# A change to a kernel

A Trainium2 kernel in raw Bass. Each change is traced through the code before it is run; then its result is given, and at the end why.

## The inputs

The reference program's inputs, by name, type and shape:

~~~text
L0_attn_x: float32 [16, 256, 128]
L0_attn_Wq: float32 [128, 128]
L0_attn_Wk: float32 [128, 128]
L0_attn_Wv: float32 [128, 128]
L0_attn_Wo: float32 [128, 128]
L0_attn_bo: float32 [128]
L0_ffn_weight_q: int8 [128, 128]
L0_ffn_weight_scale: float32 [128]
L0_ffn_bias: float32 [128]
L1_attn_Wq: float32 [128, 128]
L1_attn_bq: float32 [128]
L1_attn_Wk: float32 [128, 128]
L1_attn_bk: float32 [128]
L1_attn_Wv: float32 [128, 128]
L1_attn_bv: float32 [128]
L1_attn_W0: float32 [128, 128]
L1_attn_b0: float32 [128]
L1_ffn_W1: float32 [512, 128]
L1_ffn_b1: float32 [512]
L1_ffn_W2: float32 [128, 512]
L1_ffn_b2: float32 [128]
L2_attn_Wq: float32 [128, 128]
L2_attn_bq: float32 [128]
L2_attn_Wk: float32 [128, 128]
L2_attn_bk: float32 [128]
L2_attn_Wv: float32 [128, 128]
L2_attn_bv: float32 [128]
L2_attn_Wo: float32 [128, 128]
L2_attn_bo: float32 [128]
L2_ffn_Wg: float32 [128, 32]
L2_ffn_W1: float32 [32, 128, 64]
L2_ffn_W2: float32 [32, 64, 128]
L2_ffn_W3: float32 [32, 128, 64]
L2_ffn_Ws1: float32 [128, 128]
L2_ffn_Ws2: float32 [128, 128]
L2_ffn_Ws3: float32 [128, 128]
L3_attn_Wq: float32 [128, 1024]
L3_attn_bq: float32 [1024]
L3_attn_Wk: float32 [128, 1024]
L3_attn_bk: float32 [1024]
L3_attn_Wv: float32 [128, 1024]
L3_attn_bv: float32 [1024]
L3_attn_Wo: float32 [1024, 128]
L3_attn_bo: float32 [128]
L3_attn_gamma: float32 [64]
L3_attn_beta: float32 [64]
L3_ffn_norm_g: float32 [128]
L3_ffn_norm_b: float32 [128]
L3_ffn_slot_g: float32 [128]
L3_ffn_slot_b: float32 [128]
L3_ffn_scale: float32 [1]
L3_ffn_slot_embeds: float32 [16, 64, 128]
L3_ffn_Wg: float32 [16, 128, 256]
L3_ffn_bg: float32 [16, 256]
L3_ffn_Wu: float32 [16, 128, 256]
L3_ffn_bu: float32 [16, 256]
L3_ffn_Wd: float32 [16, 256, 128]
L3_ffn_bd: float32 [16, 128]
~~~

## The kernel

This version passes the check below. Parts that the changes do not touch are left out, as marked.

~~~python
from contextlib import ExitStack
import numpy as np
import concourse.bass as bass
from concourse import mybir
F32 = mybir.dt.float32
F32R = mybir.dt.float32r
BF16 = mybir.dt.bfloat16
I8 = mybir.dt.int8
U32 = mybir.dt.uint32
ALU = mybir.AluOpType
ACT = mybir.ActivationFunctionType
AX = mybir.AxisListType
P = 128
D = 128
B, N = 16, 256
# ... lines 16 to 85 left out
        self.ps = nc.alloc_psum_tensor("psum", [P, 8, BANK], F32)
# ... lines 87 to 111 left out
def norm_tiles(c, name, src, dst, n, dstT=None, affine=None, groups=4, biases=(), landed=None, bias_landed=None, gate=None):
    nc = c.nc
    pe, act, dve, pool = nc.tensor, nc.scalar, nc.vector, nc.gpsimd
    with ExitStack() as ctx:
# ... lines 116 to 151 left out
        def act_program():
            nc.scalar.preload_act_table_set("natural_log_exp_and_others")
            def root(i):
                w = slice(i * g, i * g + g)
                act.wait_ge(*varied(i))
                c.act_own(act.activation(rs[:, w], v[:, w], ACT.Ln))
                act.activation(rs[:, w], rs[:, w], ACT.Exp, scale=-0.5).then_inc(rooted.sem, 1)
            for i in range(groups + 1):
                if i < groups:
                    root(i)
# ... lines 162 to 255 left out
class NormBetween:
# ... lines 257 to 265 left out
    def statistics(self, n):
        c, dve = self.c, self.c.nc.vector
        dve.wait_ge(*self.complete(n))
        for t in range(TB):
            ins = dve.bn_stats(self.stats[:, t, :], self.x[:, n * TB + t, :])
        c.dve_own(ins)
        for t in range(TB):
            ins = dve.bn_aggr(self.mv[:, t, :], self.stats[:, t, :])
        c.dve_own(ins)
        dve.tensor_scalar(self.v[:, :], self.mv[:, :, 1], 1.0, 1e-5, ALU.mult, ALU.add).then_inc(self.varied.sem, 1)
    def root(self, n):
        c, act = self.c, self.c.nc.scalar
        act.wait_ge(*self.varied(n))
        c.act_own(act.activation(self.rs[:, :], self.v[:, :], ACT.Ln))
        act.activation(self.rs[:, :], self.rs[:, :], ACT.Exp, scale=-0.5).then_inc(self.rooted.sem, 1)
# ... lines 281 to 309 left out
    def move(self, n, bank):
        act = self.c.nc.scalar
        act.wait_ge(*self.turned(n))
        act.copy(self.xnT[:, n * N:(n + 1) * N], bank[:, 0:N]).then_inc(self.moved.sem, 1)
def attention8(c, x, xnT, tiles, ready, layers, beside, between, midway):
# ... lines 315 to 317 left out
    O, OT, M = c.banks[6][:, 0:N], c.banks[6][:, N:2 * N], c.banks[7]
    S = lambda p, e: c.banks[2 * (p % 2) + e]
    PT = lambda e: c.banks[4 + e]
    GQ, ROW = GQ8, ROW8
    PB = H8 // 2
    NP = NB8 * PB
# ... lines 324 to 336 left out
    scored = c.steps("scored", NP)
    weighed, summed, backed, settled = (c.steps(k, NP // 2) for k in ("weighed", "summed", "backed", "settled"))
    maxed, exped, turned = (c.steps(k, 2 * NP) for k in ("maxed", "exped", "turned"))
    even, odd = c.steps("even_moved", NP), c.steps("odd_moved", NP)
    out_turned, out_moved, through, added = (c.steps(k, NB8) for k in ("out_turned", "out_moved", "through_wo", "added"))
    between.complete = added
    def pe_program():
        for signal in ready:
            pe.wait_ge(*signal)
        def project(b, j):
            k, w = "qk"[j], layer(b)[0]
            if j and 5 <= b < B + 5:
                pe.wait_ge(*between.moved(b - 5))
# ... lines 350 to 357 left out
            if b >= B and j == 0:
                pe.wait_ge(*between.moved(b - B))
            pe.matmul(M[:, 0:N], w[k], xnT[:, tokens(b)], start=True, stop=True)
            pe.matmul(M[:, N:2 * N], w[k + "r"], xnT[:, tokens(b)],
                      start=True, stop=True).then_inc(projected.sem, 1)
        def project_v(b):
# ... lines 364 to 369 left out
            for t in range(TB):
                mm = pe.matmul(M[:, t * P:(t + 1) * P], xnT[:, tokens(b, t)], layer(b)[0]["v"], start=True, stop=True)
            mm.then_inc(projected_v.sem, 1)
        def turn_out(b):
            if b + 2 < NB8:
                pe.wait_ge(*v_ready(TB * (b + 3) - 1))
            else:
                pe.wait_ge(*added(b - 1))
            pe.wait_ge(*settled((b + 1) * PB // 2 - 1))
            for t in range(TB):
                mm = pe.transpose(M[:, t * P:(t + 1) * P], o[b % 2][:, t, :], c.ident)
            mm.then_inc(out_turned.sem, 1)
        def through_wo(b):
            pe.wait_ge(*out_moved(b))
            for t in range(TB):
                mm = pe.matmul(M[:, t * P:(t + 1) * P], oT[b % 2][:, t * P:(t + 1) * P], layer(b)[0]["o"], start=True, stop=True)
            mm.then_inc(through.sem, 1)
        def scores(p):
            b, j = divmod(p, PB)
            if j == 0:
                pe.wait_ge(*laid(2 * b + 1))
            causal = layer(b)[3]
            if p == 0:
                pe.wait_ge(*beside.scaled.all())
            if p >= 2:
                pe.wait_ge(*exped(2 * (p - 2) + 1))
            for t in range(TB):
                for e in range(2):
                    h = 2 * j + e
                    rows = slice(ROW * (h % 4), ROW * (h % 4) + ROW)
                    mm = pe.matmul(S(p, e)[:, t * N:(t + 1) * N], q[b % 2][rows, h // 4, t * P:(t + 1) * P],
                                   ks[b % 2][rows, h // 4, :], start=(t == 0 or not causal), stop=not causal,
                                   skip_group_check=causal)
            if causal:
                for e in range(2):
                    pe.matmul(S(p, e)[:, 0:N], c.mask400, c.future0, start=False, stop=True, skip_group_check=True)
                    mm = pe.matmul(S(p, e)[:, N + P:2 * N], c.mask400, c.future1, start=False, stop=True,
                                   skip_group_check=True)
            mm.then_inc(scored.sem, 1)
        def turn(p, e):
            pe.wait_ge(*exped(2 * p + e))
            if p:
                pe.wait_ge(*(even, odd)[e](p - 1))
            for kt in range(TB):
                for t in range(TB):
                    mm = pe.transpose(PT(e)[:, kt * N + t * P:kt * N + (t + 1) * P],
                                      Pr[:, p % 3, e, t, kt * P:(kt + 1) * P], c.ident)
            mm.then_inc(turned.sem, 1)
        def weigh(i):
            b, j = divmod(i, PB // 2)
            if j == 0:
                pe.wait_ge(*v_ready(TB * b + TB - 1))
            if i:
                pe.wait_ge(*settled(i - 1))
            pe.wait_ge(*even(2 * i + 1))
            pe.wait_ge(*odd(2 * i + 1))
            for kt in range(TB):
                for r in range(4):
                    h, p = 4 * j + r, 2 * i + r // 2
                    mm = pe.matmul(O[ROW * r:ROW * (r + 1), :], vz[b % 2][:, kt, h * ROW:(h + 1) * ROW],
                                   PTs[p % 4][:, r % 2, kt, :], start=(kt == 0), stop=(kt == TB - 1))
            mm.then_inc(weighed.sem, 1)
        def turn_back(i):
            pe.wait_ge(*summed(i))
            for t in range(TB):
                mm = pe.transpose(OT[:, t * P:(t + 1) * P], sums[i % 2][:, t * P:(t + 1) * P], c.ident)
            mm.then_inc(backed.sem, 1)
        for j in range(steps):
            if j < 2:
                project(0, j)
            elif j == 2:
                project_v(0)
            elif j < 5:
                project(1, j - 3)
            beside.pe_step(j)
        for p in range(NP + 7):
            b, j = divmod(p, PB)
            if p < NP:
                scores(p)
            if 2 <= p < NP + 2:
# ... lines 450 to 459 stand in the diff
                pe.wait_ge(*turned_q(2 * (b + 2)))
                between.turn(b - 3, M)
            elif j == 4 and b + 1 < NB8:
                project_v(b + 1)
            elif j == 5 and b:
# ... lines 465 to 470 stand in the diff
            dve.wait_ge(*projected(2 * b + j))
            if b or j:
                dve.wait_ge(*rotated(2 * b + j - 1))
            cos, sin = layer(b)[1][k]
            dve.scalar_tensor_tensor(out=t1[:, :], in0=M[:, 0:N], scalar=bias_of(b, k), in1=cos,
                                     op0=ALU.add, op1=ALU.mult)
            dve.scalar_tensor_tensor(out=t2[:, :], in0=M[:, N:2 * N], scalar=bias_of(b, k + "r"), in1=sin,
                                     op0=ALU.add, op1=ALU.mult).then_inc(turned_q.sem, 1)
        def lay_v(b, t):
            dve.wait_ge(*projected_v(b))
            if b >= 2:
                dve.wait_ge(*weighed((b - 1) * PB // 2 - 1))
            out = vz[b % 2][:, t, :].rearrange("p (h c) -> p h c", c=ROW)[:, :, 0:HD8]
            src = M[:, t * P:(t + 1) * P].rearrange("p (h d) -> p h d", d=HD8)
            bias = layer(b)[2]
            if bias is not None:
                dve.tensor_tensor(out, src, bias["v"].rearrange("p (h d) -> p h d", d=HD8), ALU.add).then_inc(v_ready.sem, 1)
            else:
                dve.tensor_copy(out, src).then_inc(v_ready.sem, 1)
        def maxima(p, e):
            if e == 0:
                dve.wait_ge(*scored(p))
            if p >= 4:
                dve.wait_ge(*exped(2 * (p - 4) + e))
            dve.tensor_reduce(nm[:, p % 4, e, :], S(p, e).rearrange("p (t n) -> p t n", t=TB), AX.X, ALU.max,
                              negate=True).then_inc(maxed.sem, 1)
        def settle(i):
            b, j = divmod(i, PB // 2)
            dve.wait_ge(*backed(i))
            if b >= 2:
                dve.wait_ge(*out_turned(b - 2))
            src = OT.rearrange("p (t r c) -> p t r c", t=TB, c=ROW)
            c.dve_own(dve.reciprocal(rinv[:, :, :], src[:, :, :, HD8]))
            out = o[b % 2][:, :, j * ROW:(j + 1) * ROW].rearrange("p t (r d) -> p t r d", d=HD8)
            dve.tensor_tensor(out, src[:, :, :, 0:HD8], rinv[:, :, :].unsqueeze(3).to_broadcast((P, TB, 4, HD8)),
                              ALU.mult).then_inc(settled.sem, 1)
        def move_odd(p):
            dve.wait_ge(*turned(2 * p + 1))
            if p >= 4:
                dve.wait_ge(*weighed((p - 4) // 2))
            dve.tensor_copy(PTs[p % 4][:, 1, :, :], PT(1).rearrange("p (k n) -> p k n", k=TB)).then_inc(odd.sem, 1)
        def add(b):
            dve.wait_ge(*through(b))
            if b >= B:
                dve.wait_ge(*between.biased(b - B))
            xs = x[:, b % B * TB:(b % B + 1) * TB, :]
            dve.tensor_tensor(xs, xs, M[:, 0:N].rearrange("p (t d) -> p t d", d=D), ALU.add).then_inc(added.sem, 1)
        for signal in ready:
            dve.wait_ge(*signal)
        for j in range(steps):
            if j in (0, 1):
                rope_turn(0, j)
            elif j == 2:
                lay_v(0, 0)
                lay_v(0, 1)
            elif j in (3, 4):
                rope_turn(1, j - 3)
            beside.dve_step(j)
        for p in range(NP + 8):
            b, j = divmod(p, PB)
            if p % 2 == 0 and 6 <= p < NP + 6:
                settle((p - 6) // 2)
# ... lines 533 to 550 stand in the diff
            act.wait_ge(*maxed(2 * p + e))
            if p >= 3:
                act.wait_ge(*turned(2 * (p - 3) + e))
            for t in range(TB):
                ins = act.activation(Pr[:, p % 3, e, t, :], S(p, e)[:, t * N:(t + 1) * N], ACT.Exp,
                                     bias=nm[:, p % 4, e, t:t + 1])
            ins.then_inc(exped.sem, 1)
        def move_even(p):
            act.wait_ge(*turned(2 * p))
            if p >= 4:
                act.wait_ge(*weighed((p - 4) // 2))
            act.copy(PTs[p % 4][:, 0, :, :], PT(0).rearrange("p (k n) -> p k n", k=TB)).then_inc(even.sem, 1)
        def copy_sums(i):
            act.wait_ge(*weighed(i))
            if i >= 2:
                act.wait_ge(*backed(i - 2))
            act.copy(sums[i % 2][:, :], O).then_inc(summed.sem, 1)
        def copy_out(b):
            act.wait_ge(*out_turned(b))
            if b >= 2:
                act.wait_ge(*through(b - 2))
            act.copy(oT[b % 2][:, :], M[:, 0:N]).then_inc(out_moved.sem, 1)
        for j in range(steps):
# ... lines 574 to 593 stand in the diff
            pool.wait_ge(*turned_q(2 * b + j))
            if b or j:
                pool.wait_ge(*parted(2 * b + j - 1))
            if b >= 2:
                pool.wait_ge(*away[j](32 * (b - 1) - 1))
            hi, lo = part_hi[j][:, b % 2, :], part_lo[j][:, b % 2, :]
            pool.tensor_tensor(rot[:, :], t1[:, :], t2[:, :], ALU.add).then_inc(rotated.sem, 1)
            pool.wait_ge(*rotated(2 * b + j))
            c.pool_own(pool.tensor_copy(hi, rot[:, :]))
            pool.tensor_tensor(lo, rot[:, :], hi.bitcast(F32), ALU.subtract).then_inc(parted.sem, 1)
        def lay(b, j):
            pool.wait_ge(*landed[j](32 * (b + 1) - 1))
            if b >= 2:
                pool.wait_ge(*scored((b - 1) * PB - 1))
            pool.tensor_copy((q, ks)[j][b % 2][:, :, :], spreads[j][:, :, :]).then_inc(laid.sem, 1)
        for j in range(steps):
            if j in (0, 1):
                part(0, j)
            elif j in (3, 4):
                part(1, j - 3)
            if j in (4, 5):
                lay(0, j - 4)
            beside.pool_step(j)
        for b in range(1, NB8):
            if b + 1 < NB8:
                for j in range(2):
                    part(b + 1, j)
            if 4 <= b < B + 4:
                between.add_bias(b - 4)
            for j in range(2):
                lay(b, j)
    def sp_program():
        wide = GQ * N
        for b in range(NB8):
            if b == B:
                midway()
            for j in range(2):
                box = tiles.spilled[2 * j + b % 2]
                sp.wait_ge(*parted(2 * b + j))
                if b >= 2:
                    sp.wait_ge(*landed[j](32 * (b - 1) - 1))
                for n, half in enumerate((part_hi[j][:, b % 2, :], part_lo[j][:, b % 2, :])):
                    dst = bass.AP(tensor=box, offset=n * wide, ap=[[N, GQ], [2 * wide, ROW], [1, N]])
                    sp.dma_start(dst, half.bitcast(F32)).then_inc(away[j].sem, 16)
                sp.wait_ge(*away[j](32 * (b + 1) - 1))
                if b:
                    sp.wait_ge(*laid(2 * (b - 1) + j))
                for n in range(2):
                    if j == 0:
                        src = bass.AP(tensor=box, offset=n * wide, ap=[[2 * wide, ROW], [0, 2], [1, wide]])
                        dst = bass.AP(tensor=spreads[j], offset=n * wide, ap=[[2 * wide, 2 * ROW], [1, wide]])
                    else:
                        src = bass.AP(tensor=box, offset=0, ap=[[wide, 2 * ROW], [1, wide]])
                        dst = bass.AP(tensor=spreads[j], offset=n * wide, ap=[[2 * wide, 2 * ROW], [1, wide]])
                    sp.dma_start(dst, src).then_inc(landed[j].sem, 16)
    pe_program()
    dve_program()
    act_program()
    pool_program()
    sp_program()
    c.meet(added, laid, weighed, out_moved, *beside.ends, *between.ends)
class Int8:
    G, ROUND = 4, 12582912.0
    NG = NT // 4
    steps = NG + 2
    def __init__(self, c, sb, x, xn, wq8, wscale):
        self.c, self.x, self.xn, self.wq8, self.wscale = c, x, xn, wq8, wscale
        G, NG = self.G, self.NG
        self.wf, self.wT = sb("wf", [P, D]), sb("wT", [P, D], BF16)
        self.amax, self.xs, self.xi, self.shift = sb("amax", [P, NT]), sb("xscale", [P, NT]), sb("xinv", [P, NT]), sb("shift", [P, 2])
        self.xq = [sb(f"xq{i}", [P, G, D]) for i in range(2)]
        self.xqT = [sb(f"xqT{i}", [P, G, P], BF16) for i in range(2)]
        self.ys = [sb(f"y{i}", [P, G, D]) for i in range(2)]
        self.w_cast, self.w_turned, self.w_kept = (c.steps(f"int8_{k}", 1) for k in ("cast", "wT", "kept"))
        self.inverted = c.steps("int8_inverted", 1)
        self.spun, self.rounded, self.turned, self.moved = (c.steps(f"int8_{k}", NG) for k in ("spun", "rounded", "turned", "moved"))
        self.made, self.scaled, self.added = (c.steps(f"int8_{k}", NG) for k in ("made", "scaled", "added"))
        self.ends = (self.made, self.added)
    def dve_first(self):
        c, dve = self.c, self.c.nc.vector
# ... lines 674 to 824 left out
def chunk_attention(c, name, x, xnT, w, bcol, bv, own1, block, router):
# ... lines 826 to 831 left out
    with ExitStack() as ctx:
# ... lines 833 to 840 left out
        S, TR, X, Y, M = c.banks[0:2], c.banks[2], c.banks[3], c.banks[4], dict(zip("qkv", c.banks[5:8]))
# ... lines 842 to 845 left out
        through, added = c.steps("through", B), c.steps("added", B)
        def pe_program():
            def project(ch):
                for j, kk in enumerate("qk"):
                    if ch:
                        pe.wait_ge(*qk_moved(2 * (ch - 1) + j))
                    pe.matmul(M[kk], w[kk], xnT[:, ch * CH:(ch + 1) * CH], start=True, stop=True).then_inc(projected.sem, 1)
                if ch:
                    pe.wait_ge(*v_moved(ch - 1))
                for t in range(CH // P):
                    mm = pe.matmul(M["v"][:, t * P:(t + 1) * P], xnT[:, ch * CH + t * P:ch * CH + (t + 1) * P],
# ... lines 857 to 904 left out
        def act_program():
            def keep(ch):
                for j, kk in enumerate("qk"):
# ... lines 908 to 910 left out
                    act.activation((q, k)[j][ch % 2][:, :], M[kk], ACT.Identity, bias=bcol[kk]).then_inc(qk_moved.sem, 1)
# ... lines 912 to 932 left out
        def dve_program():
            def keep(ch):
# ... lines 935 to 937 left out
                dve.tensor_tensor(V[ch % 4][:, :, :], M["v"].rearrange("p (t d) -> p t d", d=D), per_tile(bv, CH // P),
# ... lines 939 to 997 left out
        self.chosen, self.before, self.ones = sb("chosen", [P, NT * NE2], BF16), sb("before", [P, P], BF16), sb("ones", [P, P], BF16)
# ... lines 999 to 1254 left out
def slot_dispatch(c, half, xl, xlT, seT, affine, slots, Ex, Dn, nm, z, zi):
# ... lines 1256 to 1259 left out
    L, TR, X = c.banks[0:3], c.banks[3:5], c.banks[5:7]
    scored, maxed, exped = (c.steps(f"{k}", n) for k in ("scored", "maxed", "exped"))
# ... lines 1262 to 1413 left out
    scored, maxed, exped, turned = (c.steps(f"{k}", n) for k in ("scored", "maxed", "exped", "turned"))
# ... lines 1415 to 1506 left out
def final_norms(c, x, xl, xnT, xlT, se, seT, bgu, bgT, buT, cols, sc, bias, landed):
# ... lines 1508 to 1513 left out
    with ExitStack() as ctx:
# ... lines 1515 to 1522 left out
        bank = lambda i, second, q: c.banks[4 * (i % 2) + 2 * second + q]
# ... lines 1524 to 1533 left out
        def dve_program():
            def statistics(i):
                w = span(i)
                if i == NG:
                    dve.wait_ge(*landed)
                for k in range(g):
                    ins = dve.bn_stats(stats[:, i * g + k, :], source(i)[:, k, :])
                c.dve_own(ins)
                for k in range(i * g, i * g + g):
                    ins = dve.bn_aggr(mv[:, k, :], stats[:, k, :])
                c.dve_own(ins)
                dve.tensor_scalar(v[:, w], mv[:, w, 1], 1.0, EPS, ALU.mult, ALU.add).then_inc(varied.sem, 1)
# ... lines 1546 to 1564 left out
            for i in range(NG + 2):
                if i <= NG:
                    statistics(i)
# ... lines 1568 to 1574 left out
        def act_program():
            nc.scalar.preload_act_table_set("natural_log_exp_and_others")
            def root(dst, src, w, before, after):
                act.wait_ge(*before)
                c.act_own(act.activation(dst[:, w], src[:, w], ACT.Ln))
                act.activation(dst[:, w], dst[:, w], ACT.Exp, scale=-0.5).then_inc(after.sem, 1)
# ... lines 1581 to 1587 left out
            def move(i):
                act.wait_ge(*turned(i))
                if i == NG:
                    act.wait_ge(*scaled(0))
                for q in range(2):
                    b = bank(i, 0, q)
                    if i < NG:
                        ins = act.copy(xnT[:, (2 * i + q) * CH:(2 * i + q + 1) * CH], b)
                    else:
                        ins = act.activation(seT[:, q * CH:(q + 1) * CH], b, ACT.Identity, bias=BS, scale=GS)
                ins.then_inc(moved.sem, 1)
# ... lines 1599 to 1606 left out
            for i in range(NG + 3):
                if i <= NG:
                    root(rs, v, span(i), varied(i), rooted)
                if 1 <= i <= NG:
                    root(r2, v2, span(i - 1), varied2(i - 1), rooted2)
                if 2 <= i <= NG + 1:
                    scale_hat(i - 2)
                    move(i - 2)
                if 3 <= i:
                    move2(i - 3)
            move(NG)
# ... lines 1618 to 1695 left out
def iterated_attention(c, name, x, xnT, weights, brow, gamma, beta, store):
    nc = c.nc
    pe, act, dve, pool = nc.tensor, nc.scalar, nc.vector, nc.gpsimd
    O, M = c.banks[6][:, 0:N], c.banks[7]
    S = lambda p, e: c.banks[2 * (p % 2) + e]
# ... lines 1701 to 1706 left out
    with ExitStack() as ctx:
# ... lines 1708 to 1740 left out
        maxed, exped, normed, turned = (c.steps(k, 2 * NPS) for k in ("maxed", "exped", "normed", "turned"))
# ... lines 1742 to 1747 left out
        def pe_program():
            def product(u, n):
# ... lines 1750 to 1765 left out
                pe.matmul(M, xhi[:, toks], whi[k][:, cols], start=True, stop=False)
                pe.matmul(M, xhi[:, toks], wlo[k][:, cols], start=False, stop=False)
                pe.matmul(M, xlo[:, toks], whi[k][:, cols], start=False, stop=True).then_inc(produced.sem, 1)
            def turn_p(u, n):
# ... lines 1770 to 1778 left out
                for j in range(GP):
                    mm = pe.transpose(M[:, j * P:(j + 1) * P], wks[n // 2][:, n % 2, j * P:(j + 1) * P], c.ident)
# ... lines 1781 to 1816 left out
            def weigh(p):
                u, s, hp = place(p)
                if s == 0 and hp == 0:
                    pe.wait_ge(*biased(6 * u + 5))
                pe.wait_ge(*even(p))
                pe.wait_ge(*odd(p))
                if p:
                    pe.wait_ge(*pair_low(p - 1))
                for kt in range(TB):
                    for e in range(2):
                        h = 2 * hp + e
                        mm = pe.matmul(O[half(e), :], V[u % 2][:, kt, h * HD3:(h + 1) * HD3],
                                       PTs[p % 2][:, e, kt, :], start=(kt == 0), stop=(kt == TB - 1))
                mm.then_inc(weighed.sem, 1)
            def out_product(u, s):
# ... lines 1832 to 1847 left out
                for hp in range(GP):
                    for n_, (m, part) in enumerate(((qh, 0), (qh, 1), (ql, 0))):
                        mm = pe.matmul(M[:, 0:N], wo[:, u % 2 * GP + hp, part, :], m[n][:, hp, :],
# ... lines 1851 to 1856 left out
            for p in range(NPS + 4):
                u, j = divmod(p, ROUNDS)
                if 3 <= p < NPS + 3:
                    weigh(p - 3)
# ... lines 1861 to 1874 left out
            pe.matmul(M[:, 0:STEPS - 1], c.ones, tot, start=True, stop=True).then_inc(all_summed.sem, 1)
# ... lines 1876 to 1886 left out
        def act_program():
            def root(u, n):
                act.wait_ge(*varied(2 * u + n))
                if u or n:
                    act.wait_ge(*scaled(4 * u + 2 * n - 1))
                c.act_own(act.activation(rs[:, :, :], v_[:, :, :], ACT.Ln))
                act.activation(rs[:, :, :], rs[:, :, :], ACT.Exp, scale=-0.5).then_inc(rooted.sem, 1)
            def lay(u, n):
# ... lines 1895 to 1902 left out
                src = M.rearrange("p (j n) -> p j n", n=P)
# ... lines 1904 to 1947 left out
            root(0, 0)
            root(0, 1)
# ... lines 1950 to 1954 left out
            for p in range(NPS + 3):
# ... lines 1956 to 1973 left out
                if u + 1 < NU and j in (2, 6):
                    root(u + 1, j // 6)
        def dve_program():
            own = c.dve_own
            def add_bias(u, n):
# ... lines 1979 to 1985 left out
                dve.tensor_tensor(dst, M, brow["kqv"[n // 2]][:, g * GW:(g + 1) * GW], ALU.add).then_inc(biased.sem, 1)
# ... lines 1987 to 2021 left out
            def maxima(p, e):
                if e == 0:
                    dve.wait_ge(*scored(p))
                if p >= 4:
                    dve.wait_ge(*exped(2 * (p - 4) + e))
                dve.tensor_reduce(nm[:, p % 4, e, :], S(p, e).rearrange("p (t n) -> p t n", t=TB), AX.X, ALU.max,
                                  negate=True).then_inc(maxed.sem, 1)
# ... lines 2029 to 2043 left out
            def step_end(u, s):
# ... lines 2045 to 2047 left out
                if g == 0:
                    dve.tensor_copy(dst, M[:, 0:N]).then_inc(y_kept.sem, 1)
                else:
                    dve.wait_ge(*y_kept(STEPS * (u - 1) + s))
                    dve.tensor_tensor(dst, dst, M[:, 0:N], ALU.add).then_inc(y_kept.sem, 1)
# ... lines 2053 to 2070 left out
            for p in range(NPS + 5):
                u, j = divmod(p, ROUNDS)
                if 1 <= p < NPS + 1:
                    maxima(p - 1, 0)
                    maxima(p - 1, 1)
# ... lines 2076 to 2091 left out
            own(dve.tensor_scalar(flag[:, :], M[:, 0:STEPS - 1], 1e-8, None, ALU.is_lt))
# ... lines 2093 to 2180 left out
def program(nc, a, const, out):
    c = Core(nc)
    pe, act, dve, pool = nc.tensor, nc.scalar, nc.vector, nc.gpsimd
    with ExitStack() as ctx:
# ... lines 2185 to 2240 left out
        with ExitStack() as first:
# ... lines 2242 to 2260 left out
            between = NormBetween(c, lambda k, s: first.enter_context(nc.sbuf_tensor(f"between_{k}", s, F32)), x, xnT,
                                  rows["L1_attn_b0"][:, :])
            experts_in = []
            attention8(c, x, xnT, t8, (*ready, masks.all()), [(weights0, turns[0], None, True), (weights1, turns[1], bias1, False)],
                       int8, between, lambda: experts_in.extend(c.load("experts", *pairs)))
# ... lines 2266 to 2336 left out
~~~

## The check

Each version is built for the chip and then run in the instruction-level simulator with its race detector on. The run must end, and the outputs must be finite and agree with the reference within bounds. A version can fail by a data race, a semaphore race, a deadlock, NaN or inf, wrong values, a read of memory that it has not written, or a refusal by the build. The simulator fills memory that was never written with NaN and refuses most reads of bytes that still belong to an earlier tile.

## Change 1, to the kernel above

~~~diff
--- before.py
+++ after.py
@@ -450,10 +450,6 @@
                 turn(p - 2, 0)
             if 2 <= p < NP + 2:
                 turn(p - 2, 1)
-            if p % 2 == 0 and 4 <= p < NP + 4:
-                weigh((p - 4) // 2)
-            if p % 2 and 5 <= p < NP + 5:
-                turn_back((p - 5) // 2)
             if j in (0, 2) and b + 2 < NB8:
                 project(b + 2, j // 2)
             elif j == 1 and 3 <= b < B + 3:
@@ -465,6 +461,10 @@
                 turn_out(b - 1)
             elif j == 6 and b:
                 through_wo(b - 1)
+            if p % 2 == 0 and 4 <= p < NP + 4:
+                weigh((p - 4) // 2)
+            if p % 2 and 5 <= p < NP + 5:
+                turn_back((p - 5) // 2)
     def dve_program():
         def rope_turn(b, j):
             k = "qk"[j]
@@ -533,18 +533,19 @@
             if j == 7 and b:
                 add(b - 1)
             if p < NP:
+                maxima(p, 1)
+            if p < NP:
                 maxima(p, 0)
-                maxima(p, 1)
             if 2 <= p < NP + 2:
                 move_odd(p - 2)
+            if 2 <= b < B + 2 and j == 2:
+                between.statistics(b - 2)
             if j in (0, 2) and b + 2 < NB8:
                 rope_turn(b + 2, j // 2)
             elif j == 4 and b + 1 < NB8:
                 lay_v(b + 1, 0)
                 lay_v(b + 1, 1)
-            if 2 <= b < B + 2 and j == 1:
-                between.statistics(b - 2)
-            elif 2 <= b < B + 2 and j == 3:
+            if 2 <= b < B + 2 and j == 6:
                 between.refine(b - 2)
     def act_program():
         def exps(p, e):
@@ -574,20 +575,21 @@
             beside.act_step(j)
         for p in range(NP + 7):
             b, j = divmod(p, PB)
+            if j == 6 and b:
+                copy_out(b - 1)
             if p % 2 and 5 <= p < NP + 5:
                 copy_sums((p - 5) // 2)
-            if j == 6 and b:
-                copy_out(b - 1)
+            if j == 2 and 3 <= b < B + 3:
+                between.move(b - 3, M)
+            if 2 <= b < B + 2 and j == 4:
+                between.root(b - 2)
             if 2 <= p < NP + 2:
                 move_even(p - 2)
-            if j == 2 and 3 <= b < B + 3:
-                between.move(b - 3, M)
             if p < NP:
                 exps(p, 0)
+            if p < NP:
                 exps(p, 1)
-            if j == 2 and 2 <= b < B + 2:
-                between.root(b - 2)
-            elif j == 4 and 2 <= b < B + 2:
+            if 2 <= b < B + 2 and j == 7:
                 between.normalise(b - 2)
     def pool_program():
         def part(b, j):
~~~

### Trace

1. The hunks in order.
- PE loop: `weigh` (bank 6 `O`, `PTs`, `weighed`) and `turn_back` (bank 6 `OT`, `sums`, `backed`) go after the project/turn/through block, which uses bank 7 `M`.
- DVE loop: `maxima(p, 1)` is issued before `maxima(p, 0)` (`S(p, e)`, banks 0 to 3, `nm`, `maxed`). `between.statistics` goes from j == 1 to j == 2, ahead of `rope_turn`; `between.refine` goes from j == 3 to j == 6.
- ACT loop: `copy_out` goes before `copy_sums`; `between.move` comes ahead of `move_even` at j == 2; `between.root` goes from j == 2 to j == 4, ahead of the exps; `between.normalise` goes from j == 4 to j == 7. The `exps` pair keeps its order.

2. PE move. The j cases printed imply blocks with j up to 7, so PB = 8 is taken. Can a wait in the middle block need the delayed `weigh` or `turn_back`? `turn_out(b-1)` at p = 8b+5 waits `settled(4b-1)`. That settle is issued by DVE at p = 2(4b-1)+6 = 8b+4 and needs `backed(4b-1)`, from PE at p = 8b+3. That is two trips earlier, so it closes. `through_wo(b-1)` at j == 6 waits `out_moved(b-1)`, from ACT at j == 6 behind `move_even(p-2)` of earlier trips, whose turns PE has issued; no `weigh` of trip 8b+6 is needed. Part of `project`'s waiting is left out, so only the printed part closes: `between.moved(b-5)` for `project(b+2, 1)` at j == 2 is `moved(b-3)`, from ACT's `move` at the same j.

3. ACT copies. At odd p `copy_sums` runs; `copy_out` runs at j == 6, an even p. They never share a trip, so the swap changes no order.

4. Between chain. `statistics(b-2)` at DVE p = 8b+2 waits `added(b-2)`, issued at j == 7 of block b-1: earlier on the same queue. `root(b-2)` at ACT p = 8b+4 waits `varied(b-2)`. `refine` at DVE 8b+6 comes after `root` at ACT 8b+4, and `normalise` at ACT 8b+7 follows. PE's `between.turn(b-3, M)` at 8b+1 comes after the `normalise(b-3)` of ACT p = 8(b-1)+7. `move(b-3)` at ACT 8b+2 waits `turned`, from PE 8b+1. The bodies of `refine` and `normalise` are left out, but no cycle appears in the printed order.

5. DVE maxima, p = 0. Is a read of the score bank still ordered after the matmuls? The body says `if e == 0:` `dve.wait_ge(*scored(p))`. Only the e = 0 call waits. The first call is now `maxima(0, 1)`: e = 1 skips that wait, and `if p >= 4` skips the other. So `dve.tensor_reduce(nm[:, 0, 1, :], S(0, 1)...)` reads bank 1 with no wait on `scored(0)`. PE's `scores(0)` writes that bank with `S(p, e)[:, t * N:(t + 1) * N]` and increments `scored` only on the last matmul. Nothing DVE has waited on earlier on printed lines (the signals in `ready`, `projected`, `projected_v`, `rotated`) comes after `scores(0)`; PE issues `scores(0)` after its whole first loop. The read and the write are unordered.

6. A middle trip, p = 9. `S(9, 1)` is bank 3. `maxima(9, 1)` waits `exped(2*5+1)`, which is p = 5's exps and only frees the `nm` slot. DVE's latest `scored` wait is `scored(8)`, from the preceding `maxima(8, 0)`. PE's `scores(9)` may still be writing bank 3. The Trainium skill (PSUM page) says that TensorE writing and VectorE reading one bank and quadrant at once is not arbitrated: it raises a collision error and gives wrong data. The last trip, p = NP-1, has the same shape.

7. The consumers. `maxed` rises in issue order: its first increment now comes from e = 1. `exps(0, 0)` waits `maxed(0)`, which `maxima(0, 1)` meets, then reads `S(0, 0)` and `nm[:, 0, 0, :]`. The latter is written only by `maxima(0, 0)`, the next DVE instruction, so the ACT read races that write too, and could see unwritten `nm`. ACT's read of `S(0, 0)` also loses the order it inherited through `scored(0)`. `exps(0, 1)` waits for both increments and is fine for `nm`. These faults follow step 5's on the queue.

8. Weighing. The PE and ACT moves close on the printed lines. The swapped maxima break an order on every trip: bank 1 is read by DVE while PE's write to it is not ordered, at p = 0 and before any value is consumed. The unwritten `nm` and wrong or NaN values come later and are consequences. Since increments come from one engine in order, the semaphores themselves are not raced. Every wait is still met, so no deadlock is expected from the swap. The forecast is a data race on the score banks, first met at `maxima(0, 1)` against `scores(0)`.

Verdict before the run: it fails with a data race (chance of passing: 2 in 100).

### Result

The version failed with a data race.

~~~text
PsumBankConflict: PSUM bank conflict (core 0): PE WRITE(psum) and the earlier DVE READ(psum) both use PSUM bank 1, partitions 0-31, and nothing orders them: the earlier instruction is DVE instruction #177 and engine PE is only synchronized with DVE instructions through #176.
Prior Instruction I-7887 : DVE TensorReduce out=[dt.float32@sb_a8_nm_set+2:[[16, 128], [1, 2]]] in=[dt.float32@psum_set+512:[[4096, 128], [256, 2], [1, 256]]] op=AluOpType.max axis=AxisListType.X negate=True  update:S[maxed]++1
Current Instruction I-510 :  PE Matmult out=[dt.float32@psum_set+512:[[4096, 128], [1, 256]]] in=[dt.float32r@sb_a8_k0_set+32768:[[1024, 32], [1, 256]], dt.float32r@sb_a8_q0_set+32768:[[1024, 32], [1, 128]]] start_tensor_calc=True stop_tensor_calc=False tile_size=(32, 128) tile_position=(32, 0) 
~~~

## Trying a fix

Step 5 found this fault. DVE #177, the reduce into `nm` at offset 2, is `maxima(0, 1)`, and the PE matmul is `scores(0)` writing bank 1. The `scored` wait must sit in the first call, e = 1. By step 7, `exps(p, 0)` must also count both `maxed` increments.

~~~diff
--- before.py
+++ after.py
@@ -489,5 +489,5 @@
                 dve.tensor_copy(out, src).then_inc(v_ready.sem, 1)
         def maxima(p, e):
-            if e == 0:
+            if e == 1:
                 dve.wait_ge(*scored(p))
             if p >= 4:
@@ -550,5 +550,5 @@
     def act_program():
         def exps(p, e):
-            act.wait_ge(*maxed(2 * p + e))
+            act.wait_ge(*maxed(2 * p + 1 - e))
             if p >= 3:
                 act.wait_ge(*turned(2 * (p - 3) + e))
~~~

`maxima(p, 1)` now waits `scored(p)`, and `maxima(p, 0)` follows it on the queue. `exps(p, 0)` waits for increment 2p + 2, so both maxima are done before either exponential and before `exped` frees the banks. No cycle arises, since both maxima are issued together and need only `scored(p)` and older `exped` counts. The remaining risk is the moved norm steps, whose `refine` and `normalise` bodies are left out; their printed order looks sound. Chance of passing: 86 in 100.

The patched version passed the check.

The run confirms that the two edits cure the fault with the swapped `maxima` order kept; the patched version was not run on a chip. It gives up the overlap of `exps(p, 0)` with the second reduce of its trip. Neither edit was tested alone. `iterated_attention` has the same guard, but its calls stand as `maxima(p - 1, 0)`, then `maxima(p - 1, 1)`, so nothing needs mending there.

## Why change 1 failed

A wait covers what stands behind it on its own queue, so where both calls rely on one guarded wait, it must belong to the call issued first. Before the change the e = 0 call led and protected the e = 1 read. `scored` rises on the last matmul of `scores(p)`, and PE matmuls complete in order, so one wait covers both banks.

A chip would be harmed too (not run): the read can return contents from before the scores, and the Trainium skill (PSUM page) says that TensorE writing and VectorE reading the same bank and quadrant at once raises an error and mostly returns wrong data.

The trace in hindsight. Step 5 decided it, and step 6 carries it to later trips. Recounted: `S(9, 1)` is bank 3, `exped(2*5+1)` belongs to p = 5, and settle index 4b-1 falls at p = 8b+4.

PB = 8 in step 2 is inferred from the j cases, not printed, and part of the waiting in `project` is left out. Step 4 rests partly on the left-out bodies of `refine` and `normalise`; the patched version keeps those moves and passes in the simulator. Step 7's second fault, `exps(0, 0)` released by the wrong `maxed` increment, is met in the patched version by the index `2 * p + 1 - e`. No run shows that fault separately.

To carry over. When two calls of one helper are swapped, check whether a wait inside it is guarded by an argument such as `if e == 0:`, because the other call may rely on queue order behind that wait, and count which increment each consumer of the helper's semaphore then receives.
